# A change to a kernel

A Trainium2 kernel in raw Bass. Each change is traced through the code before it is run; then its result is given, and at the end why.

## The inputs

From the reference program:

~~~python
kernel_name = 'mk_conv_preact_d2_conv_nchw64_r2_44e20b'
~~~

The reference program's inputs, by name, type and shape:

~~~text
x: float32 [2, 32, 48, 48]
L0_conv_W1: float32 [16, 32]
L0_conv_b1: float32 [16]
L0_conv_a1: float32 [1]
L0_conv_W2: float32 [16, 32]
L0_conv_b2: float32 [16]
L0_conv_a2: float32 [1]
L0_conv_Wa: float32 [32, 32]
L0_conv_ba: float32 [32]
L0_conv_aa: float32 [1]
L0_conv_Wd: float32 [32, 32, 3, 3]
L0_conv_bd: float32 [32]
~~~

## The kernel

This version passes the check below. Parts that the changes do not touch are left out, as marked.

~~~python
from contextlib import ExitStack
import concourse.bass as bass
import concourse.mybir as mybir
import numpy as np
F32 = mybir.dt.float32
F32R = mybir.dt.float32r
ALU = mybir.AluOpType
ACT = mybir.ActivationFunctionType
AX = mybir.AxisListType
B, C, H, W = 2, 32, 48, 48
CR = C // 2
Q = H * W
HL, WL = H // 2, W // 2
L = HL * WL
HALF = L // 2
ROWS = 8
CHUNK = ROWS * W
NCH = Q // CHUNK
QUARTER = Q // 4
REFQ = L // 4
GN_EPS = 1e-5
NORM_EPS = 1e-4
SOFTMAX_SCALE = 10.0
TPC = 3
JW = W // TPC
NT = B * NCH * TPC
NG = B * NCH
LAG = 3
FILL = TPC * LAG
KP = WL + 1
PT = (HL + 2) * KP + 2
KROWS = 5
KB = 5
KEYS = [KROWS * KP] * 4 + [(HL - 4 * KROWS) * KP]
ZT = [1, 2, 3, 4, 5, 0]
P0, P1, P2, P3, P4, P5, PAIR0, Z1 = (0, 3), 6, 9, 12, 15, 18, (21, 24), 27
NTILES = 30
SLOT = [None, P1, P2, P3, P4, P5]
SUMS = {"pair0": 0, "z1": 3, "pair2": 6, "z2": 7, "z3": 12, "pair4": 15, "z4": 16}
SUMS_EVERY = {"pair0": 1, "z1": 1, "pair2": 2, "z2": 2, "z3": 1, "pair4": 2, "z4": 2}
NSUMS = 21
NTILE_EDGES = 3
NPOOL_EDGES = NTILE_EDGES
SUMS_FOR = [6, 12, 15, 21, 21, 21]
GP = W + 2
P_W1, P_W2, P_WA, P_WD = 0, 96, 192, 288
P_B1, P_B2, P_BA, P_A1, P_A2, P_AA, P_BD = 576, 577, 578, 579, 580, 581, 582
NP = 584
F_W1, F_WA, NF = 0, 96, 96 + 4 * C
HALFQ = Q // 2
BLOCKS = NCH + 2
SHIFTS = [(0, 3), (-1, 3), (1, 2)]
IM2COL = len(SHIFTS) + 3
EMPTIES = {"mean": "dve", "bias_2": "dve", "bias_1": "dve", "bias_a": "dve", "conv2": "dve", "conv1": "dve", "emb": "dve", "ek": "dve", "norm": "dve", "inorm": "dve", "zn": "act", "d1": "dve",
           "d2": "dve"}
BEFORE = [
# ... lines 57 to 59 left out
SPREAD = [
# ... lines 61 to 67 left out
SPLIT_LEAD = 10
def stages(b, *names):
    return [(name, b, i) for name, n in names for i in range(n)]
def side_jobs():
    before = [(name, 0, k) for name, parts in BEFORE for k in parts]
# ... lines 73 to 80 left out
def sums_done(b, name, jb):
    return NSUMS * b + SUMS[name] + SUMS_EVERY[name] * jb + 1
def program(nc, x, params, dct, x1_copy, out):
    before, gaps, behind = side_jobs()
# ... lines 85 to 91 left out
    def emptied(n):
        eng = EMPTIES[plan[n][0]]
        return eng, sum(EMPTIES[name] == eng for name, _, _ in plan[:n + 1])
    with ExitStack() as ctx:
        def sb(name, shape, dt=F32):
            return ctx.enter_context(nc.sbuf_tensor(name, shape, dt))
        def pb(name, shape):
            return ctx.enter_context(nc.psum_tensor(name, shape, F32))
        def sem(name):
            return ctx.enter_context(nc.semaphore(name))
        def sems(name, n=B):
            return [sem(f"{name}{i}") for i in range(n)]
        ident = sb("ident", [128, 128])
# ... lines 105 to 120 left out
        sign = sb("sign", [128, 3])
# ... lines 122 to 129 left out
        nt = sb("nt", [128, NTILES, PT])
        yh = sb("yh", [128, KB, CHUNK], F32R)
        yl = sb("yl", [128, KB, CHUNK], F32R)
        kh = [sb(f"kh{b}", [128, KB, 128], F32R) for b in range(B)]
        kl = [sb(f"kl{b}", [128, KB, 128], F32R) for b in range(B)]
        wdf = sb("wdf", [128, 128])
        wdh = sb("wdh", [128, 128], F32R)
        wdl = sb("wdl", [128, 128], F32R)
        th = sb("th", [128, CHUNK], F32R)
        tl = sb("tl", [128, CHUNK], F32R)
        vim = sb("vim", [128, Q])
        v2 = sb("v2", [128, Q])
        mh = sb("mh", [128, 2, CHUNK], F32R)
# ... lines 143 to 153 left out
        with ExitStack() as over:
            def tmp(name, shape, dt=F32):
                return over.enter_context(nc.sbuf_tensor(name, shape, dt))
# ... lines 157 to 172 left out
        res = [sb(f"res{b}", [2 * H, C // 2 * W]) for b in range(B)]
        ps = pb("ps", [128, 2, 512])
        zt = pb("zt", [128, 2, 512])
        yt = pb("yt", [128, 512])
        pd = pb("pd", [128, 512])
        pm = pb("pm", [128, 2, 512])
        s_par = sem("params_in")
        s_wdin = sem("output_weights_in")
# ... lines 181 to 189 left out
        s_tiles = sem("tile_edges_zeroed")
# ... lines 191 to 207 left out
        s_sign = sem("slope_signs")
        s_zero = sem("operands_zeroed")
        s_khi = sem("embed_high")
        s_wd = sem("output_weights_split")
        s_var = sems("variance")
        s_root = sems("inverse_root")
        s_x2 = sems("ref_x")
# ... lines 215 to 232 left out
        s_pn = sem("softmax")
        s_add = sem("row_sums")
        s_zt = sem("sums_turned")
        s_yh = sem("sums_high")
        s_yl = sem("sums_low")
        s_mb = sem("values_block_done")
        s_th = sem("values_high")
        s_tl = sem("values_low")
        s_wdm = sem("output_taps_done")
        s_fin = sem("x1_chunk")
        s_var2 = sems("variance2")
        s_root2 = sems("inverse_root2")
# ... lines 245 to 249 left out
        def F(ap):
            return ap.bitcast(F32)
        def bank(n):
            if n < nbefore:
                return (pm[:, 0, :], pm[:, 1, :], yt[:, :], pd[:, :])[n % 4]
            return pm[:, n % 2, :]
        def wait_emptied(eng, name, b, i):
            who, count = emptied(misc_no[name, b, i])
            eng.wait_ge(s_free[who], count)
        def group(eng, name, b, i):
            n = misc_no[name, b, i]
            eng.wait_ge(s_mf, n + 1)
            return bank(n)
        def strided(ap, start, *dims):
            return bass.AP(ap.tensor, ap.offset + start, [list(ap.ap[0])] + [list(d) for d in dims])
        def place_free(eng):
            eng.wait_ge(s_mf, misc_no["ek", B - 1, 1] + 1)
            for t in range(NCH):
                eng.wait_ge(s_mim[t], 16 * IM2COL * B)
            eng.wait_ge(s_wim[B - 1], 16 * IM2COL)
        def perform(jobs, handlers):
            for name, b, i in jobs:
                if name in handlers:
                    handlers[name](b, i)
        def x1(b):
            return v2[64 + C * b:64 + C * (b + 1), :]
        def scores_of(t):
            return zt if t < FILL and t % 2 else ps
        def tile_of(g, jb):
            b, t = g // NCH, g % NCH
            return (SLOT[t] if t else P0[b]) + jb
        def keys_at(tile, row, n, shift=0):
            at = (row + 1) * KP + 1 + shift
            return nt[:, tile, at:at + n]
        def chunk_rows(src, t, col=0, width=W):
            return strided(src, W * t + col, (W * NCH, ROWS), (1, width))
        def by_column_group(chunk):
            return strided(chunk, 0, (JW, ROWS), (JW * ROWS, TPC), (1, JW))
        def in_column_groups(src, t):
            return strided(src, CHUNK * t, (W, ROWS), (JW, TPC), (1, JW))
        def turned(bank, rows, dh=0, col=0, width=W):
            return strided(bank[0:rows, :], GP * (1 + dh) + 1 + col, (GP, ROWS), (1, width))
        @block.sync
        def _(sp):
            def load_x(b, quarters):
                src = x[b].rearrange("c h w -> c (h w)")
                if b:
                    sp.wait_ge(s_mf, misc_no["conv1", b - 1, ROWS - 1] + 1)
                for r in quarters:
                    sp.dma_start(x4[b][C * r:C * (r + 1), :],
                                 src[:, QUARTER * r:QUARTER * (r + 1)]).then_inc(s_x4[b], 16)
            def load_copies(b):
                if b:
                    sp.wait_ge(s_xl[b - 1], 2)
                for k in range(3):
                    sp.dma_start(x3f[C * k:C * (k + 1), :],
                                 x[b].rearrange("c h w -> c (h w)")).then_inc(s_x3[b], 16)
# ... lines 307 to 319 left out
            def ref_patches(b):
                sp.wait_ge(s_const, 6)
                sp.wait_ge(s_wimg[b], 1)
                if b:
                    sp.wait_ge(s_w[b - 1], 2)
                im2col(wimg, 1, WL, L, wim, wim8, slice(0, L), s_wim[b])
            def match_patches(b):
                sp.wait_ge(s_const, 6)
                sp.wait_ge(s_mimg[b], 1)
                for t in range(NCH):
                    if b:
                        sp.wait_ge(s_split, NCH * (b - 1) + t + 1)
                    im2col(mimg, 1 + CHUNK * t, CHUNK, CHUNK, vim, v2 if b or t else None, slice(CHUNK * t, CHUNK * (t + 1)), s_mim[t])
            def output_weights():
                sp.wait_ge(s_wdin, 1)
                for u in range(2):
                    for v in range(2):
                        for si in range(u + 1):
                            for sj in range(v + 1):
                                tap = 3 * (0 if si else u + 1) + (0 if sj else v + 1)
                                k, n = C * (2 * u + v), C * (2 * si + sj)
                                sp.dma_start(wdf[k:k + C, n:n + C],
                                             params[0:C, P_WD + C * tap:P_WD + C * (tap + 1)]).then_inc(s_wdin, 16)
            load_x(0, range(2))
            output_weights()
            load_copies(0)
            for b in range(B):
                sp.dma_start(x1(b), x[b].rearrange("c h w -> c (h w)")).then_inc(s_xin[b], 16)
            sp.dma_start(cosm[:, :], dct).then_inc(s_cos, 16)
            ref_patches(0)
            load_x(1, range(4))
            match_patches(0)
            load_copies(1)
            ref_patches(1)
            match_patches(1)
            for b in range(B):
                sp.wait_ge(s_fin, 4 * NCH * (b + 1))
                sp.dma_start(x1_copy[b], x1(b)).then_inc(s_x1out[b], 16)
                sp.wait_ge(s_x1out[b], 16)
                place_free(sp)
                pairs = x1_copy[b].rearrange("(p t) (h w) -> t h p w", t=2, w=W)
                for t in range(2):
                    dst = xr[b][H * t:H * (t + 1), :].rearrange("h (p w) -> h p w", w=W)
                    sp.dma_start(dst, pairs[t]).then_inc(s_xr[b], 16)
            for b in range(B):
                for i in range(2):
                    wait_emptied(sp, "d2", b, i)
                    dst = out[b].rearrange("(g p t) k l -> g t k p l", g=2, t=2)
                    for t in range(2):
# ... lines 369 to 372 left out
        def _(pool):
            chain = [0]
            def link(ins):
                chain[0] += 1
                ins.then_inc(pool_chain, 1)
                pool.wait_ge(pool_chain, chain[0])
# ... lines 379 to 387 left out
            def zeros():
                pool.memset(wdf[:, :], 0.0).then_inc(s_wdin, 1)
# ... lines 390 to 400 left out
            def inverse_root(m, half, var_ready, ready):
                pool.wait_ge(var_ready, 1)
                pool.tensor_tensor(m[:, 3:4], m[:, 1:2], half, ALU.pow).then_inc(ready, 1)
                pool.wait_ge(ready, 1)
            def mean(b, _):
                inverse_root(gm[b][:, :], mhalf[:, :], s_var[b], s_root[b])
            def squares(b, _):
# ... lines 408 to 412 left out
                src = wimg[32:64, 0:n]
                pool.tensor_tensor(sq[32:64, 1:1 + n], src, src, ALU.mult).then_inc(s_sqp[b], 1)
                pool.wait_ge(s_sqp[b], 1)
                pool.wait_ge(s_sq[b], 2)
# ... lines 417 to 419 left out
            def output_weights():
                pool.wait_ge(s_wdin, 1 + 16 * 9)
                pool.wait_ge(s_sign, 1)
                link(pool.tensor_tensor(wdf[:, :], wdf[:, :], sign[:, 2:3].to_broadcast([128, 128]), ALU.mult))
                link(pool.tensor_copy(wdh[:, :], wdf[:, :]))
                pool.tensor_tensor(wdl[:, :], wdf[:, :], F(wdh[:, :]), ALU.subtract).then_inc(s_wd, 1)
            def inverse_norms(b, _):
                wait_emptied(pool, "norm", b, 0)
                pool.tensor_tensor(nrm[:, 6:12], nrm[:, 0:6], mhalf[0:96, 0:1].to_broadcast([96, 6]),
                                   ALU.pow).then_inc(s_inv[b], 1)
                pool.wait_ge(s_inv[b], 1)
            def query_low(b, i):
# ... lines 432 to 437 left out
                low = by_column_group(mr[32:48, k, :])
                pool.tensor_tensor(low, in_column_groups(v2[32:48, :], i), F(low), ALU.subtract).then_inc(s_split, 1)
                pool.wait_ge(s_split, g + 1)
            def total(b, name, jb, dst, to, one, row1, other, row2, rows):
                n = KP * rows - 1
                pool.tensor_tensor(nt[:, dst, (to + 1) * KP + 1:(to + 1) * KP + 1 + n],
                                   nt[:, one, (row1 + 1) * KP + 1:(row1 + 1) * KP + 1 + n],
                                   nt[:, other, (row2 + 1) * KP + 1:(row2 + 1) * KP + 1 + n],
                                   ALU.add).then_inc(s_add, 1)
                pool.wait_ge(s_add, sums_done(b, name, jb))
            def row_sums(g, jb):
                b, t = g // NCH, g % NCH
                if t == 0:
                    return
                pool.wait_ge(s_pn, TPC * g + jb + 1)
                if t == 1:
                    total(b, "pair0", jb, PAIR0[b] + jb, -1, P0[b] + jb, -1, P1 + jb, 0, HL + 1)
                elif t == 2:
                    if b:
                        pool.wait_ge(s_zt, KB * (NCH * (b - 1) + 1))
                    total(b, "z1", jb, Z1 + jb, 0, PAIR0[b] + jb, -1, P2 + jb, 1, HL)
                elif t == 3:
                    if b and jb == 0:
                        pool.wait_ge(s_zt, KB * (NCH * (b - 1) + 5))
                        pool.memset(nt[:, P1:P5, 0:KP], 0.0).then_inc(s_edge, 1)
                        pool.wait_ge(s_edge, b)
                    total(b, "pair2", jb, P2 + jb, -1, P2 + jb, -1, P3 + jb, 0, HL + 1)
                    total(b, "z2", jb, P1 + jb, -1, P2 + jb, 0, P1 + jb, -1, HL)
                elif t == 4:
                    total(b, "z3", jb, P2 + jb, -1, P2 + jb, -1, P4 + jb, 1, HL)
                elif t == 5:
                    total(b, "pair4", jb, P4 + jb, -1, P4 + jb, -1, P5 + jb, 0, HL + 1)
                    total(b, "z4", jb, P3 + jb, -1, P4 + jb, 0, P3 + jb, -1, HL)
            def deviation(b, i):
                rows = slice(64 + C * b, 64 + C * (b + 1))
                inverse_root(mv2[rows, :], mhalf[rows, :], s_var2[b], s_root2[b])
# ... lines 474 to 477 left out
            output_weights()
            pool.wait_ge(s_wd, 1)
            for s in range(steps):
                if s < NT:
                    row_sums(s // TPC, s % TPC)
                for n in range(3):
                    perform(gaps.get((s, n), []), handlers)
            perform(behind, handlers)
        @block.tensor
        def _(pe):
            def misc(name, b, i):
                n = misc_no[name, b, i]
                if n < nbefore:
                    if n >= 4:
                        wait_emptied(pe, *plan[n - 4])
                else:
                    wait_emptied(pe, *plan[max(n - 2, nbefore - 1)])
                return bank(n)
            def mean(b, _):
                pe.wait_ge(s_stat[b], 1)
                if b == 0:
                    pe.wait_ge(s_comb, 1)
                o = misc("mean", b, 0)
                nc.tensor.matmul(o[:, 0:2], comb[:, :, :].rearrange("p q c -> p (q c)"), mv[:, :], start=True,
                                 stop=True).then_inc(s_mf, 1)
            def bias_2(b, _):
                pe.wait_ge(s_wb2[b], 1)
                o = misc("bias_2", b, 0)
                nc.tensor.matmul(o[0:96, 0:1], wb2[:, 0, :], gm[b][:, 2:3], start=True, stop=True).then_inc(s_mf, 1)
            def bias_1(b, _):
                if b == 0:
                    pe.wait_ge(s_wb1, 1)
                else:
                    pe.wait_ge(s_wsf[b], 2)
                o = misc("bias_1", b, 0)
                w = wb1[0:C, 0, :] if b == 0 else wsf[0:C, F_W1:F_W1 + 96]
                nc.tensor.matmul(o[0:96, 0:1], w, gm[b][0:C, 0:1], start=True, stop=True).then_inc(s_mf, 1)
            def bias_a(b, _):
                pe.wait_ge(s_wsf[b], 1)
                o = misc("bias_a", b, 0)
                nc.tensor.matmul(o[:, 0:1], wsf[0:C, F_WA:F_WA + 4 * C], gm[b][0:C, 0:1], start=True,
                                 stop=True).then_inc(s_mf, 1)
# ... lines 520 to 550 left out
                last.then_inc(s_mf, 1)
            def embed_turned(b, i):
                wait_emptied(pe, "emb", b, 1)
                o = misc("ek", b, i)
                for k, blk in enumerate(range(4) if i == 0 else range(4, 5)):
                    n, at = KEYS[blk], KROWS * KP * blk
                    last = nc.tensor.transpose(o[0:n, 128 * k:128 * (k + 1)], emb[:, at:at + n], ident[:, :])
                last.then_inc(s_mf, 1)
            def norm(b, _):
                pe.wait_ge(s_sv[b], 1)
                pe.wait_ge(s_const, 2)
                o = misc("norm", b, 0)
                for n in range(6):
                    last = nc.tensor.matmul(o[0:96, n:n + 1], sv[:, 96 * n:96 * (n + 1)], ones[0:96, 0:1], start=True,
                                            stop=True)
                last.then_inc(s_mf, 1)
            def inverse_norms(b, i):
                pe.wait_ge(s_inv[b], 1)
                o = misc("inorm", b, i)
                for n in range(3):
                    last = nc.tensor.matmul(o[:, 96 * n:96 * (n + 1)],
                                            nrm[:, 6 + 3 * i + n:7 + 3 * i + n].to_broadcast([96, 128]), ident[0:96, 0:96],
                                            start=True, stop=True)
                last.then_inc(s_mf, 1)
# ... lines 575 to 589 left out
            def turn(k, blk):
                b, i = k // NCH, k % NCH
                n, r = KEYS[blk], KROWS * blk
                m = KB * k + blk
                if blk == 0:
                    pe.wait_ge(s_add, NSUMS * b + SUMS_FOR[i])
                if m >= 2:
                    pe.wait_ge(s_yl, m - 1)
                else:
                    pe.wait_ge(s_ex, FILL)
                sources = ([(Z1, 0, 0)], [(P1, -1, 0)], [(P2, -1, 0)], [(P3, -1, 0)],
                           [(P4, -1, 0), (P0[b], 1, -1)], [(PAIR0[b], 0, 0), (P5, -1, 1)])[i]
                work = [(place + jb, dr, dh, JW * jb + dj, -dj) for place, dr, dh in sources
                        for jb in range(TPC) for dj in (0, -1, 1)]
                for at, (tile, dr, dh, col, shift) in enumerate(work):
                    last = nc.tensor.matmul(turned(zt[:, m % 2, :], n, dh, col, JW), keys_at(tile, r + dr, n, shift),
                                            ident[:, :], start=at == 0, stop=at == len(work) - 1, is_transpose=True,
                                            skip_group_check=True)
                last.then_inc(s_zt, 1)
            def values(k, blk):
                b, n = k // NCH, KEYS[blk]
                pe.wait_ge(s_yl, KB * k + blk + 1)
                if blk == 0:
                    if k % NCH == 0:
                        wait_emptied(pe, "ek", b, 1)
                    if k:
                        pe.wait_ge(s_tl, k)
                for at, (e, y) in enumerate(((kh, yh), (kh, yl), (kl, yh))):
                    last = nc.tensor.matmul(yt[:, 0:CHUNK], e[b][0:n, blk, :], y[0:n, blk, :],
                                            start=blk == 0 and at == 0, stop=blk == KB - 1 and at == 2)
                last.then_inc(s_mb, 1)
            def taps(k):
                pe.wait_ge(s_tl, k + 1)
                if k == 0:
                    pe.wait_ge(s_wd, 1)
                else:
                    pe.wait_ge(s_fin, 4 * k)
                for at, (d, y) in enumerate(((wdh, th), (wdh, tl), (wdl, th))):
                    last = nc.tensor.matmul(pd[:, 0:CHUNK], d[:, :], y[:, :], start=at == 0, stop=at == 2)
                last.then_inc(s_wdm, 1)
            def x1_turned(b, i):
                part = slice(64 + C * b, 64 + C * (b + 1))
                pe.wait_ge(s_xd[b], i + 1)
                o = misc("zn", b, i)
                for k in range(16):
                    at = W * (16 * i + k)
                    last = nc.tensor.transpose(o[0:W, C * k:C * (k + 1)], xd[part, at:at + W], ident[part, part])
                last.then_inc(s_mf, 1)
# ... lines 638 to 646 left out
            def cosine_h(b, i):
                pe.wait_ge(s_cosl, 1)
                wait_emptied(pe, "d1", b, i)
                o = misc("d2", b, i)
                cols = slice(CHUNK * i, CHUNK * (i + 1))
                for n, (lhs, rhs) in enumerate(((cosh, d1h), (cosh, d1l), (cosl, d1h))):
                    last = nc.tensor.matmul(o[0:2 * H, 0:CHUNK], lhs[:, :], rhs[:, cols], start=n == 0, stop=n == 2)
                last.then_inc(s_mf, 1)
# ... lines 655 to 659 left out
            for s in range(steps):
# ... lines 661 to 669 left out
                if k >= 0 and j == 0:
                    turn(k, 1)
                if k >= 0 and j == 1:
                    if k:
                        taps(k - 1)
                    values(k, 0)
                    turn(k, 2)
                if k >= 0 and j == 2:
# ... lines 678 to 683 left out
                if k >= 0 and j == 2:
                    values(k, 3)
            values(NG - 1, 4)
            taps(NG - 1)
            perform(behind, handlers)
        @block.scalar
        def _(act):
            def zeros():
                act.wait_ge(s_const, 2)
                def zero(dst, done):
                    shape = list(dst.shape)
                    one = strided(ones[0:shape[0], :], 0, *[(0, n) for n in shape[1:]])
                    nc.scalar.activation(dst, one, ACT.Copy, scale=0.0).then_inc(done, 1)
                zero(nt[:, :, 0:KP], s_tiles)
                zero(nt[:, :, PT - KP - 2:], s_tiles)
                zero(strided(nt[:, 0, :], KP, (PT, NTILES), (KP, HL)), s_tiles)
                zero(mr[:, :, :], s_zero)
                for b in range(B):
                    zero(wr[b][:, :], s_zero)
            def x3_high(b, i):
                act.wait_ge(s_x3[b], 48)
                if b:
                    act.wait_ge(s_mf, misc_no["emb", b - 1, 1] + 1)
                cols = slice(HALFQ * i, HALFQ * (i + 1))
                nc.scalar.activation(x3[:, cols], x3f[:, cols], ACT.Copy).then_inc(s_xh[b], 1)
            def ninth_taps(b, _):
                act.wait_ge(s_const, 6)
                act.wait_ge(s_mimg[b], 1)
                at = 1 + 2 * CHUNK + SHIFTS[2][0]
                for n in range(3):
                    nc.scalar.dma_start(v2[CR * n:CR * (n + 1), 0:CHUNK],
                                        mimg[64:64 + CR, at:at + CHUNK]).then_inc(s_mim[0], 16)
            def residual(b, _):
                act.wait_ge(s_xin[b], 16)
                act.wait_ge(s_bd6, 1)
                part = slice(64 + C * b, 64 + C * (b + 1))
                nc.scalar.activation(v2[part, :], v2[part, :], ACT.Identity, bias=bd6[part, 0:1]).then_inc(s_xres[b], 1)
# ... lines 721 to 729 left out
            def embed_high(b, i):
                o = group(act, "ek", b, i)
                n, first, blocks = (KEYS[0], 0, 4) if i == 0 else (KEYS[4], 4, 1)
                nc.scalar.activation(kh[b][0:n, first:first + blocks, :],
                                     o[0:n, 0:128 * blocks].rearrange("p (k c) -> p k c", c=128),
                                     ACT.Copy).then_inc(s_khi, 1)
# ... lines 736 to 747 left out
            def squares(b, _):
                act.wait_ge(s_const, 6)
                act.wait_ge(s_wimg[b], 1)
                if b:
                    act.wait_ge(s_sv[b - 1], 1)
                n = L + 2 * WL
                nc.scalar.activation(sq[0:32, 1:1 + n], wimg[0:32, 1:1 + n], ACT.Square).then_inc(s_sq[b], 1)
                nc.scalar.activation(sq[64:96, 1:1 + n], wimg[64:96, 2:2 + n], ACT.Square).then_inc(s_sq[b], 1)
            def keys_high(b, i):
                if b == 0:
                    act.wait_ge(s_zero, 3)
                cols = slice(HALF * i, HALF * (i + 1))
                act.wait_ge(s_wsc[b], i + 1)
                nc.scalar.activation(wh[b][:, cols], wim[:, cols], ACT.Copy).then_inc(s_whi[b], 1)
                wait_emptied(act, "inorm", b, i)
                nc.scalar.activation(wr[b][0:48, cols], wim8[0:48, cols], ACT.Copy).then_inc(s_whi[b], 1)
            def exp(t):
                g, jb = t // TPC, t % TPC
                act.wait_ge(s_mx, t + 1)
                if t == 0:
                    act.wait_ge(s_tiles, NTILE_EDGES)
                if g > NCH:
                    act.wait_ge(s_zt, KB * (g - NCH + 1))
                nc.scalar.activation(strided(nt[:, tile_of(g, jb), :], KP + 1, (KP * HL // 2, 2), (KP, HL // 2), (1, WL)),
                                     strided(scores_of(t)[:, 0, :], 0, (512, 2), (WL, HL // 2), (1, WL)), ACT.Exp,
                                     bias=negm[:, t % 2:t % 2 + 1], accum_out=psm[:, t % 2:t % 2 + 1]).then_inc(s_ex, 1)
            def softmax(t):
                k = t % 2
                act.wait_ge(s_rec, t + 1)
                tile = nt[:, tile_of(t // TPC, t % TPC), KP + 1:KP + KP * HL]
                nc.scalar.activation(tile, tile, ACT.Copy, scale=rps[:, k:k + 1]).then_inc(s_pn, 1)
            def sums_high(k, blk):
                n, m = KEYS[blk], KB * k + blk
                act.wait_ge(s_zt, m + 1)
                if k:
                    act.wait_ge(s_mb, m - KB + 1)
                nc.scalar.activation(yh[0:n, blk, :].rearrange("p (h j) -> p h j", j=W), turned(zt[:, m % 2, :], n),
                                     ACT.Copy).then_inc(s_yh, 1)
            def values_high(k):
                act.wait_ge(s_mb, KB * (k + 1))
                if k:
                    act.wait_ge(s_wdm, k)
                nc.scalar.activation(th[:, :], yt[:, 0:CHUNK], ACT.Copy).then_inc(s_th, 1)
            def x1_turned(b, i):
                if i == 0:
                    if b:
                        act.wait_ge(s_mf, misc_no["d1", b - 1, 1] + 1)
                    else:
                        place_free(act)
                o = group(act, "zn", b, i)
                nc.scalar.activation(zn[:, :, 16 * i:16 * (i + 1)], o[0:W, 0:512].rearrange("w (h c) -> w c h", c=C),
                                     ACT.Copy).then_inc(s_free["act"], 1)
            def cosine_w(b, i):
                if b and i == 0:
                    act.wait_ge(s_mf, misc_no["d2", b - 1, 1] + 1)
                o = group(act, "d1", b, i)
                nc.scalar.activation(d1h[:, CHUNK * i:CHUNK * (i + 1)], o[0:2 * H, 0:CHUNK], ACT.Copy).then_inc(s_d1h, 1)
# ... lines 805 to 820 left out
            for s in range(steps):
# ... lines 822 to 828 left out
                perform(gaps.get((s, 0), []), handlers)
                if k >= 0 and j == 0:
                    sums_high(k, 0)
                    if k:
                        values_high(k - 1)
                if k >= 0 and j == 1:
                    sums_high(k, 2)
                perform(gaps.get((s, 1), []), handlers)
                if s + 1 < NT:
                    softmax(s + 1)
                if k >= 0 and j == 2:
                    sums_high(k, 4)
                perform(gaps.get((s, 2), []), handlers)
            values_high(NG - 1)
            perform(behind, handlers)
        @block.vector
        def _(dve):
            chain = [0]
            def link(ins):
                chain[0] += 1
                ins.then_inc(dve_chain, 1)
                dve.wait_ge(dve_chain, chain[0])
            def row_statistics(src, rows, stats, chunks):
                for i in chunks:
                    link(nc.vector.bn_stats(stats[rows, i, :], src[:, CHUNK * i:CHUNK * (i + 1)]))
            def variance(rows, stats, m, var_ready):
                link(nc.vector.bn_aggr(m[rows, 0:2], stats[rows, :, :]))
                nc.vector.tensor_scalar_add(m[rows, 1:2], m[rows, 1:2], GN_EPS).then_inc(var_ready, 1)
# ... lines 857 to 865 left out
            def mean(b, _):
                o = group(dve, "mean", b, 0)
                link(nc.vector.tensor_copy(gm[b][:, 0:1], o[:, 0:1]))
                link(nc.vector.scalar_tensor_tensor(out=gm[b][:, 2:3], in0=gm[b][:, 0:1], scalar=gm[b][:, 0:1],
                                                    in1=o[:, 1:2], op0=ALU.mult, op1=ALU.subtract))
                nc.vector.tensor_scalar(gm[b][:, 1:2], gm[b][:, 2:3], -1.0, GN_EPS, ALU.mult, ALU.add).then_inc(s_var[b], 1)
                dve.wait_ge(s_var[b], 1)
                nc.vector.tensor_scalar_mul(gm[b][:, 2:3], o[:, 0:1], 4.0).then_inc(s_free["dve"], 1)
            def x3_low(b, i):
                dve.wait_ge(s_xh[b], i + 1)
                part, cols = slice(C, 2 * C), slice(HALFQ * i, HALFQ * (i + 1))
                nc.vector.tensor_tensor(x3[part, cols], x3f[part, cols], F(x3[part, cols]),
                                        ALU.subtract).then_inc(s_xl[b], 1)
            def constants():
                dve.wait_ge(s_const, 1)
                quarters = strided(ident[:, :], 0, (1, C), (C, 4))
                link(nc.vector.tensor_reduce(comb1[:, :], quarters, AX.X, ALU.add))
                nc.vector.tensor_scalar_mul(comb[:, :, :], strided(comb1[:, :], 0, (0, 4), (1, C)), 0.25).then_inc(s_comb, 1)
                link(nc.vector.tensor_reduce(mask[:, :], ident[:, :].rearrange("p (q c) -> p q c", c=C), AX.X, ALU.add))
                link(nc.vector.memset(F(wsta[:, :]), 0.0))
                link(nc.vector.memset(emb[:, :], 0.0))
# ... lines 887 to 932 left out
            def biases(name, b, rows, col):
                o = group(dve, name, b, 0)
                link(nc.vector.scalar_tensor_tensor(out=bias[0:rows, col:col + 1], in0=par[0:rows, P_B1 + col:P_B1 + col + 1],
                                                    scalar=sign[0:rows, col:col + 1], in1=o[0:rows, 0:1], op0=ALU.mult,
                                                    op1=ALU.subtract))
                nc.vector.tensor_tensor(sbias[0:rows, col:col + 1], bias[0:rows, col:col + 1],
                                        par[0:rows, P_A1 + col:P_A1 + col + 1], ALU.mult).then_inc(s_free["dve"], 1)
            def edges(image, row, rows, ready):
                link(nc.vector.memset(strided(image[32:64, :], row, (row, rows)), 0.0))
                nc.vector.memset(strided(image[64:96, :], 1, (row, rows)), 0.0).then_inc(ready, 1)
# ... lines 943 to 978 left out
            def embed(b, i):
                if b and i == 0:
                    dve.wait_ge(s_mf, misc_no["ek", b - 1, 1] + 1)
                prelu("emb", b, i, 128, 2, strided(emb[:, :], HL // 2 * KP * i, (KP, HL // 2), (1, WL)))
# ... lines 983 to 990 left out
            def norms(b, _):
                o = group(dve, "norm", b, 0)
                nc.vector.tensor_scalar_max(nrm[:, 0:6], o[0:96, 0:6], NORM_EPS ** 2).then_inc(s_free["dve"], 1)
# ... lines 994 to 1009 left out
            def maximum(t):
                dve.wait_ge(s_sc, t + 1)
                nc.vector.tensor_reduce(negm[:, t % 2:t % 2 + 1], scores_of(t)[:, :, 0:HALF], AX.XY, ALU.max,
                                        negate=True).then_inc(s_mx, 1)
            def inverse_sum(t):
                k = t % 2
                dve.wait_ge(s_ex, t + 1)
                nc.vector.reciprocal(rps[:, k:k + 1], psm[:, k:k + 1]).then_inc(s_rec, 1)
            def sums_low(k, blk):
                n, m = KEYS[blk], KB * k + blk
                dve.wait_ge(s_yh, m + 1)
                if k:
                    dve.wait_ge(s_mb, m - KB + 1)
                nc.vector.tensor_tensor(yl[0:n, blk, :].rearrange("p (h j) -> p h j", j=W), turned(zt[:, m % 2, :], n),
                                        F(yh[0:n, blk, :]).rearrange("p (h j) -> p h j", j=W),
                                        ALU.subtract).then_inc(s_yl, 1)
            def values_low(k):
                dve.wait_ge(s_th, k + 1)
                if k:
                    dve.wait_ge(s_wdm, k)
                nc.vector.tensor_tensor(tl[:, :], yt[:, 0:CHUNK], F(th[:, :]), ALU.subtract).then_inc(s_tl, 1)
            def finish(k, n):
                b, t = k // NCH, ZT[k % NCH]
                if n == 0:
                    dve.wait_ge(s_wdm, k + 1)
                    if k % NCH == 0:
                        dve.wait_ge(s_xres[b], 1)
                si, sj = n // 2, n % 2
                rows = ROWS - 1 if si and t == NCH - 1 else ROWS
                cols = W - sj
                image = strided(x1(b), W * (t + si) + sj, (W * NCH, rows), (1, cols))
                tap = strided(pd[C * n:C * (n + 1), :], 0, (W, rows), (1, cols))
                nc.vector.scalar_tensor_tensor(out=image, in0=tap, scalar=1.0 / 6.0, in1=image, op0=ALU.mult,
                                               op1=ALU.add).then_inc(s_fin, 1)
                dve.wait_ge(s_fin, 4 * k + n + 1)
            def x1_rows(b):
                return slice(64 + C * b, 64 + C * (b + 1))
            def x1_statistics(b, i):
                row_statistics(x1(b), x1_rows(b), bnst2, (i,))
            def x1_deviation(b, _):
                variance(x1_rows(b), bnst2, mv2, s_var2[b])
# ... lines 1051 to 1060 left out
            def cosine_w_low(b, i):
                o = group(dve, "d1", b, i)
                dve.wait_ge(s_d1h, 2 * b + i + 1)
                cols = slice(CHUNK * i, CHUNK * (i + 1))
                nc.vector.tensor_tensor(d1l[:, cols], o[0:2 * H, 0:CHUNK], F(d1h[:, cols]),
                                        ALU.subtract).then_inc(s_free["dve"], 1)
            def cosine_split(b, _):
                if b == 0:
                    dve.wait_ge(s_cos, 16)
                    link(nc.vector.tensor_copy(cosh[:, :], cosm[:, :]))
                    nc.vector.tensor_tensor(cosl[:, :], cosm[:, :], F(cosh[:, :]), ALU.subtract).then_inc(s_cosl, 1)
            def result(b, i):
                if i == 0:
                    dve.wait_ge(s_xr[b], 16 * 2)
                o = group(dve, "d2", b, i)
                cols = slice(CHUNK * i, CHUNK * (i + 1))
                nc.vector.tensor_tensor(res[b][:, cols], o[0:2 * H, 0:CHUNK], xr[b][:, cols],
                                        ALU.add).then_inc(s_free["dve"], 1)
# ... lines 1079 to 1091 left out
            for s in range(steps):
# ... lines 1093 to 1105 left out
                    inverse_sum(s + 1)
                if k >= 0 and j == 0:
                    sums_low(k, 0)
                    if k:
                        values_low(k - 1)
                perform(gaps.get((s, 1), []), handlers)
                if k >= 0 and j == 1:
                    sums_low(k, 2)
# ... lines 1114 to 1117 left out
                        finish(k - 1, 3)
                    sums_low(k, 4)
                perform(gaps.get((s, 2), []), handlers)
            values_low(NG - 1)
            for n in range(4):
                finish(NG - 1, n)
            perform(behind, handlers)
def kernel(**inputs):
# ... lines 1126 to 1132 left out
        rows = slice(32 * r, 32 * (r + 1))
# ... lines 1134 to 1148 left out
    ins = [nc.dram_tensor(n, v.shape, F32, kind="ExternalInput").ap() for n, v in arrays.items()]
    out = nc.dram_tensor("out", (B, C, H, W), F32, kind="ExternalOutput").ap()
    x1_copy = nc.dram_tensor("x1_copy", (B, C, H * W), F32, kind="Internal").ap()
# ... lines 1152 to 1154 left out
~~~

## The check

Each version is built for the chip and then run in the instruction-level simulator with its race detector on. The run must end, and the outputs must be finite and agree with the reference within bounds. A version can fail by a data race, a semaphore race, a deadlock, NaN or inf, wrong values, a read of memory that it has not written, or a refusal by the build. The simulator fills memory that was never written with NaN and refuses most reads of bytes that still belong to an earlier tile.

## Change 1, to the kernel above

~~~diff
--- before.py
+++ after.py
@@ -33,15 +33,16 @@
 KB = 5
 KEYS = [KROWS * KP] * 4 + [(HL - 4 * KROWS) * KP]
 ZT = [1, 2, 3, 4, 5, 0]
-P0, P1, P2, P3, P4, P5, PAIR0, Z1 = (0, 3), 6, 9, 12, 15, 18, (21, 24), 27
+P0, P1, P2, P3, P4, P5, PAIR0 = 0, 3, 6, 9, 12, 15, (18, 21)
+DOWN0, UP5 = 24, 27
 NTILES = 30
-SLOT = [None, P1, P2, P3, P4, P5]
-SUMS = {"pair0": 0, "z1": 3, "pair2": 6, "z2": 7, "z3": 12, "pair4": 15, "z4": 16}
-SUMS_EVERY = {"pair0": 1, "z1": 1, "pair2": 2, "z2": 2, "z3": 1, "pair4": 2, "z4": 2}
-NSUMS = 21
-NTILE_EDGES = 3
+SLOT = [P0, P1, P2, P3, P4, P5]
+SUMS = {"pair0": 0, "z1": 3, "pair2": 6, "z2": 7, "z3": 12, "pair4": 15, "z4": 16, "z5": 21, "z0": 24}
+SUMS_EVERY = {"pair0": 1, "z1": 1, "pair2": 2, "z2": 2, "z3": 1, "pair4": 2, "z4": 2, "z5": 1, "z0": 1}
+NSUMS = 27
+NTILE_EDGES = 4
 NPOOL_EDGES = NTILE_EDGES
-SUMS_FOR = [6, 12, 15, 21, 21, 21]
+SUMS_FOR = [6, 12, 15, 21, 24, 27]
 GP = W + 2
 P_W1, P_W2, P_WA, P_WD = 0, 96, 192, 288
 P_B1, P_B2, P_BA, P_A1, P_A2, P_AA, P_BD = 576, 577, 578, 579, 580, 581, 582
@@ -133,10 +134,6 @@
         kh = [sb(f"kh{b}", [128, KB, 128], F32R) for b in range(B)]
         kl = [sb(f"kl{b}", [128, KB, 128], F32R) for b in range(B)]
         wdf = sb("wdf", [128, 128])
-        wdh = sb("wdh", [128, 128], F32R)
-        wdl = sb("wdl", [128, 128], F32R)
-        th = sb("th", [128, CHUNK], F32R)
-        tl = sb("tl", [128, CHUNK], F32R)
         vim = sb("vim", [128, Q])
         v2 = sb("v2", [128, Q])
         mh = sb("mh", [128, 2, CHUNK], F32R)
@@ -173,8 +170,7 @@
         res = [sb(f"res{b}", [2 * H, C // 2 * W]) for b in range(B)]
         ps = pb("ps", [128, 2, 512])
         zt = pb("zt", [128, 2, 512])
-        yt = pb("yt", [128, 512])
-        pd = pb("pd", [128, 512])
+        yt = pb("yt", [128, 2, 512])
         pm = pb("pm", [128, 2, 512])
         s_par = sem("params_in")
         s_wdin = sem("output_weights_in")
@@ -208,7 +204,9 @@
         s_sign = sem("slope_signs")
         s_zero = sem("operands_zeroed")
         s_khi = sem("embed_high")
-        s_wd = sem("output_weights_split")
+        s_wd = sem("output_weights_signed")
+        s_down0 = sem("row_after_shifted_in")
+        s_up5 = sem("row_before_shifted_in")
         s_var = sems("variance")
         s_root = sems("inverse_root")
         s_x2 = sems("ref_x")
@@ -235,10 +233,7 @@
         s_zt = sem("sums_turned")
         s_yh = sem("sums_high")
         s_yl = sem("sums_low")
-        s_mb = sem("values_block_done")
-        s_th = sem("values_high")
-        s_tl = sem("values_low")
-        s_wdm = sem("output_taps_done")
+        s_mb = sem("taps_block_done")
         s_fin = sem("x1_chunk")
         s_var2 = sems("variance2")
         s_root2 = sems("inverse_root2")
@@ -251,7 +246,7 @@
             return ap.bitcast(F32)
         def bank(n):
             if n < nbefore:
-                return (pm[:, 0, :], pm[:, 1, :], yt[:, :], pd[:, :])[n % 4]
+                return (pm[:, 0, :], pm[:, 1, :], yt[:, 0, :], yt[:, 1, :])[n % 4]
             return pm[:, n % 2, :]
         def wait_emptied(eng, name, b, i):
             who, count = emptied(misc_no[name, b, i])
@@ -276,8 +271,8 @@
         def scores_of(t):
             return zt if t < FILL and t % 2 else ps
         def tile_of(g, jb):
-            b, t = g // NCH, g % NCH
-            return (SLOT[t] if t else P0[b]) + jb
+            t = g % NCH
+            return SLOT[t] + jb
         def keys_at(tile, row, n, shift=0):
             at = (row + 1) * KP + 1 + shift
             return nt[:, tile, at:at + n]
@@ -287,8 +282,8 @@
             return strided(chunk, 0, (JW, ROWS), (JW * ROWS, TPC), (1, JW))
         def in_column_groups(src, t):
             return strided(src, CHUNK * t, (W, ROWS), (JW, TPC), (1, JW))
-        def turned(bank, rows, dh=0, col=0, width=W):
-            return strided(bank[0:rows, :], GP * (1 + dh) + 1 + col, (GP, ROWS), (1, width))
+        def turned(bank, rows, col=0, width=W):
+            return strided(bank[0:rows, :], 1 + col, (GP, ROWS), (1, width))
         @block.sync
         def _(sp):
             def load_x(b, quarters):
@@ -340,6 +335,18 @@
                                 k, n = C * (2 * u + v), C * (2 * si + sj)
                                 sp.dma_start(wdf[k:k + C, n:n + C],
                                              params[0:C, P_WD + C * tap:P_WD + C * (tap + 1)]).then_inc(s_wdin, 16)
+            def row_after(b):
+                for jb in range(TPC):
+                    sp.wait_ge(s_pn, TPC * NCH * b + jb + 1)
+                    if b:
+                        sp.wait_ge(s_add, sums_done(b - 1, "z5", jb))
+                    sp.dma_start(nt[0:128 - JW, DOWN0 + jb, :], nt[JW:128, P0 + jb, :]).then_inc(s_down0, 16)
+            def row_before(b):
+                for jb in range(TPC):
+                    sp.wait_ge(s_pn, TPC * (NCH * (b + 1) - 1) + jb + 1)
+                    if b:
+                        sp.wait_ge(s_add, sums_done(b - 1, "z0", jb))
+                    sp.dma_start(nt[JW:128, UP5 + jb, :], nt[0:128 - JW, P5 + jb, :]).then_inc(s_up5, 16)
             load_x(0, range(2))
             output_weights()
             load_copies(0)
@@ -349,10 +356,16 @@
             ref_patches(0)
             load_x(1, range(4))
             match_patches(0)
+            sp.wait_ge(s_tiles, NTILE_EDGES)
+            row_after(0)
             load_copies(1)
             ref_patches(1)
             match_patches(1)
+            row_before(0)
+            row_after(1)
             for b in range(B):
+                if b:
+                    row_before(b)
                 sp.wait_ge(s_fin, 4 * NCH * (b + 1))
                 sp.dma_start(x1_copy[b], x1(b)).then_inc(s_x1out[b], 16)
                 sp.wait_ge(s_x1out[b], 16)
@@ -420,9 +433,7 @@
             def output_weights():
                 pool.wait_ge(s_wdin, 1 + 16 * 9)
                 pool.wait_ge(s_sign, 1)
-                link(pool.tensor_tensor(wdf[:, :], wdf[:, :], sign[:, 2:3].to_broadcast([128, 128]), ALU.mult))
-                link(pool.tensor_copy(wdh[:, :], wdf[:, :]))
-                pool.tensor_tensor(wdl[:, :], wdf[:, :], F(wdh[:, :]), ALU.subtract).then_inc(s_wd, 1)
+                pool.tensor_tensor(wdf[:, :], wdf[:, :], sign[:, 2:3].to_broadcast([128, 128]), ALU.mult).then_inc(s_wd, 1)
             def inverse_norms(b, _):
                 wait_emptied(pool, "norm", b, 0)
                 pool.tensor_tensor(nrm[:, 6:12], nrm[:, 0:6], mhalf[0:96, 0:1].to_broadcast([96, 6]),
@@ -445,17 +456,24 @@
                                    nt[:, other, (row2 + 1) * KP + 1:(row2 + 1) * KP + 1 + n],
                                    ALU.add).then_inc(s_add, 1)
                 pool.wait_ge(s_add, sums_done(b, name, jb))
+            def wrapped_sums(b, jb):
+                for n in (2 * jb, 2 * jb + 1):
+                    name, at = ("z5", "z0")[n // TPC], n % TPC
+                    if name == "z5":
+                        total(b, "z5", at, P4 + at, -1, P4 + at, -1, DOWN0 + at, 1, HL)
+                    else:
+                        pool.wait_ge(s_up5, 16 * (TPC * b + at + 1))
+                        total(b, "z0", at, PAIR0[b] + at, 0, PAIR0[b] + at, 0, UP5 + at, -1, HL)
             def row_sums(g, jb):
                 b, t = g // NCH, g % NCH
                 if t == 0:
                     return
                 pool.wait_ge(s_pn, TPC * g + jb + 1)
                 if t == 1:
-                    total(b, "pair0", jb, PAIR0[b] + jb, -1, P0[b] + jb, -1, P1 + jb, 0, HL + 1)
+                    total(b, "pair0", jb, PAIR0[b] + jb, -1, P0 + jb, -1, P1 + jb, 0, HL + 1)
                 elif t == 2:
-                    if b:
-                        pool.wait_ge(s_zt, KB * (NCH * (b - 1) + 1))
-                    total(b, "z1", jb, Z1 + jb, 0, PAIR0[b] + jb, -1, P2 + jb, 1, HL)
+                    pool.wait_ge(s_down0, 16 * (TPC * b + jb + 1))
+                    total(b, "z1", jb, P0 + jb, 0, PAIR0[b] + jb, -1, P2 + jb, 1, HL)
                 elif t == 3:
                     if b and jb == 0:
                         pool.wait_ge(s_zt, KB * (NCH * (b - 1) + 5))
@@ -480,6 +498,8 @@
             for s in range(steps):
                 if s < NT:
                     row_sums(s // TPC, s % TPC)
+                if s >= TPC * NCH and s // TPC % NCH == 0:
+                    wrapped_sums(s // TPC // NCH - 1, s % TPC)
                 for n in range(3):
                     perform(gaps.get((s, n), []), handlers)
             perform(behind, handlers)
@@ -551,10 +571,12 @@
                 last.then_inc(s_mf, 1)
             def embed_turned(b, i):
                 wait_emptied(pe, "emb", b, 1)
+                pe.wait_ge(s_wd, 1)
                 o = misc("ek", b, i)
                 for k, blk in enumerate(range(4) if i == 0 else range(4, 5)):
                     n, at = KEYS[blk], KROWS * KP * blk
-                    last = nc.tensor.transpose(o[0:n, 128 * k:128 * (k + 1)], emb[:, at:at + n], ident[:, :])
+                    last = nc.tensor.matmul(o[0:n, 128 * k:128 * (k + 1)], emb[:, at:at + n], wdf[:, :], start=True,
+                                            stop=True)
                 last.then_inc(s_mf, 1)
             def norm(b, _):
                 pe.wait_ge(s_sv[b], 1)
@@ -597,12 +619,10 @@
                     pe.wait_ge(s_yl, m - 1)
                 else:
                     pe.wait_ge(s_ex, FILL)
-                sources = ([(Z1, 0, 0)], [(P1, -1, 0)], [(P2, -1, 0)], [(P3, -1, 0)],
-                           [(P4, -1, 0), (P0[b], 1, -1)], [(PAIR0[b], 0, 0), (P5, -1, 1)])[i]
-                work = [(place + jb, dr, dh, JW * jb + dj, -dj) for place, dr, dh in sources
-                        for jb in range(TPC) for dj in (0, -1, 1)]
-                for at, (tile, dr, dh, col, shift) in enumerate(work):
-                    last = nc.tensor.matmul(turned(zt[:, m % 2, :], n, dh, col, JW), keys_at(tile, r + dr, n, shift),
+                place, dr = ((P0, 0), (P1, -1), (P2, -1), (P3, -1), (P4, -1), (PAIR0[b], 0))[i]
+                work = [(place + jb, JW * jb + dj, -dj) for jb in range(TPC) for dj in (0, -1, 1)]
+                for at, (tile, col, shift) in enumerate(work):
+                    last = nc.tensor.matmul(turned(zt[:, m % 2, :], n, col, JW), keys_at(tile, r + dr, n, shift),
                                             ident[:, :], start=at == 0, stop=at == len(work) - 1, is_transpose=True,
                                             skip_group_check=True)
                 last.then_inc(s_zt, 1)
@@ -612,21 +632,12 @@
                 if blk == 0:
                     if k % NCH == 0:
                         wait_emptied(pe, "ek", b, 1)
-                    if k:
-                        pe.wait_ge(s_tl, k)
+                    if k >= 2:
+                        pe.wait_ge(s_fin, 4 * (k - 1))
                 for at, (e, y) in enumerate(((kh, yh), (kh, yl), (kl, yh))):
-                    last = nc.tensor.matmul(yt[:, 0:CHUNK], e[b][0:n, blk, :], y[0:n, blk, :],
+                    last = nc.tensor.matmul(yt[:, k % 2, 0:CHUNK], e[b][0:n, blk, :], y[0:n, blk, :],
                                             start=blk == 0 and at == 0, stop=blk == KB - 1 and at == 2)
                 last.then_inc(s_mb, 1)
-            def taps(k):
-                pe.wait_ge(s_tl, k + 1)
-                if k == 0:
-                    pe.wait_ge(s_wd, 1)
-                else:
-                    pe.wait_ge(s_fin, 4 * k)
-                for at, (d, y) in enumerate(((wdh, th), (wdh, tl), (wdl, th))):
-                    last = nc.tensor.matmul(pd[:, 0:CHUNK], d[:, :], y[:, :], start=at == 0, stop=at == 2)
-                last.then_inc(s_wdm, 1)
             def x1_turned(b, i):
                 part = slice(64 + C * b, 64 + C * (b + 1))
                 pe.wait_ge(s_xd[b], i + 1)
@@ -670,8 +681,6 @@
                 if k >= 0 and j == 0:
                     turn(k, 1)
                 if k >= 0 and j == 1:
-                    if k:
-                        taps(k - 1)
                     values(k, 0)
                     turn(k, 2)
                 if k >= 0 and j == 2:
@@ -684,7 +693,6 @@
                 if k >= 0 and j == 2:
                     values(k, 3)
             values(NG - 1, 4)
-            taps(NG - 1)
             perform(behind, handlers)
         @block.scalar
         def _(act):
@@ -696,7 +704,8 @@
                     nc.scalar.activation(dst, one, ACT.Copy, scale=0.0).then_inc(done, 1)
                 zero(nt[:, :, 0:KP], s_tiles)
                 zero(nt[:, :, PT - KP - 2:], s_tiles)
-                zero(strided(nt[:, 0, :], KP, (PT, NTILES), (KP, HL)), s_tiles)
+                zero(strided(nt[:, 0, :], KP, (PT, NTILES - 2 * TPC), (KP, HL)), s_tiles)
+                zero(nt[:, DOWN0:NTILES, KP:PT - KP - 2], s_tiles)
                 zero(mr[:, :, :], s_zero)
                 for b in range(B):
                     zero(wr[b][:, :], s_zero)
@@ -766,7 +775,7 @@
                 act.wait_ge(s_mx, t + 1)
                 if t == 0:
                     act.wait_ge(s_tiles, NTILE_EDGES)
-                if g > NCH:
+                if g >= NCH:
                     act.wait_ge(s_zt, KB * (g - NCH + 1))
                 nc.scalar.activation(strided(nt[:, tile_of(g, jb), :], KP + 1, (KP * HL // 2, 2), (KP, HL // 2), (1, WL)),
                                      strided(scores_of(t)[:, 0, :], 0, (512, 2), (WL, HL // 2), (1, WL)), ACT.Exp,
@@ -783,11 +792,6 @@
                     act.wait_ge(s_mb, m - KB + 1)
                 nc.scalar.activation(yh[0:n, blk, :].rearrange("p (h j) -> p h j", j=W), turned(zt[:, m % 2, :], n),
                                      ACT.Copy).then_inc(s_yh, 1)
-            def values_high(k):
-                act.wait_ge(s_mb, KB * (k + 1))
-                if k:
-                    act.wait_ge(s_wdm, k)
-                nc.scalar.activation(th[:, :], yt[:, 0:CHUNK], ACT.Copy).then_inc(s_th, 1)
             def x1_turned(b, i):
                 if i == 0:
                     if b:
@@ -829,8 +833,6 @@
                 perform(gaps.get((s, 0), []), handlers)
                 if k >= 0 and j == 0:
                     sums_high(k, 0)
-                    if k:
-                        values_high(k - 1)
                 if k >= 0 and j == 1:
                     sums_high(k, 2)
                 perform(gaps.get((s, 1), []), handlers)
@@ -839,7 +841,6 @@
                 if k >= 0 and j == 2:
                     sums_high(k, 4)
                 perform(gaps.get((s, 2), []), handlers)
-            values_high(NG - 1)
             perform(behind, handlers)
         @block.vector
         def _(dve):
@@ -1023,22 +1024,17 @@
                 nc.vector.tensor_tensor(yl[0:n, blk, :].rearrange("p (h j) -> p h j", j=W), turned(zt[:, m % 2, :], n),
                                         F(yh[0:n, blk, :]).rearrange("p (h j) -> p h j", j=W),
                                         ALU.subtract).then_inc(s_yl, 1)
-            def values_low(k):
-                dve.wait_ge(s_th, k + 1)
-                if k:
-                    dve.wait_ge(s_wdm, k)
-                nc.vector.tensor_tensor(tl[:, :], yt[:, 0:CHUNK], F(th[:, :]), ALU.subtract).then_inc(s_tl, 1)
             def finish(k, n):
                 b, t = k // NCH, ZT[k % NCH]
                 if n == 0:
-                    dve.wait_ge(s_wdm, k + 1)
+                    dve.wait_ge(s_mb, KB * (k + 1))
                     if k % NCH == 0:
                         dve.wait_ge(s_xres[b], 1)
                 si, sj = n // 2, n % 2
                 rows = ROWS - 1 if si and t == NCH - 1 else ROWS
                 cols = W - sj
                 image = strided(x1(b), W * (t + si) + sj, (W * NCH, rows), (1, cols))
-                tap = strided(pd[C * n:C * (n + 1), :], 0, (W, rows), (1, cols))
+                tap = strided(yt[C * n:C * (n + 1), k % 2, :], 0, (W, rows), (1, cols))
                 nc.vector.scalar_tensor_tensor(out=image, in0=tap, scalar=1.0 / 6.0, in1=image, op0=ALU.mult,
                                                op1=ALU.add).then_inc(s_fin, 1)
                 dve.wait_ge(s_fin, 4 * k + n + 1)
@@ -1106,8 +1102,6 @@
                     inverse_sum(s + 1)
                 if k >= 0 and j == 0:
                     sums_low(k, 0)
-                    if k:
-                        values_low(k - 1)
                 perform(gaps.get((s, 1), []), handlers)
                 if k >= 0 and j == 1:
                     sums_low(k, 2)
@@ -1118,7 +1112,6 @@
                         finish(k - 1, 3)
                     sums_low(k, 4)
                 perform(gaps.get((s, 2), []), handlers)
-            values_low(NG - 1)
             for n in range(4):
                 finish(NG - 1, n)
             perform(behind, handlers)
~~~

### Trace

1. Hunks in order.
 - Constants: P0 becomes one slot group 0-2, PAIR0 = (18, 21), DOWN0 = 24, UP5 = 27, Z1 is gone, NSUMS = 27, four tile-edge zeros, new SUMS_FOR.
 - Buffers: wdh, wdl, th and tl are gone. `pd` folds into `yt` as two banks.
 - Semaphores: s_th, s_tl and s_wdm are gone. s_down0 and s_up5 are new, one semaphore each.
 - Helpers: `bank`, `tile_of`, and `turned` without dh.
 - SP: `row_after` and `row_before`, each three SBUF to SBUF DMAs per image.
 - Pool: `output_weights` shortened; `wrapped_sums` added; z1 goes to P0.
 - PE: `embed_turned` multiplies by wdf; `turn` has one source; `values` alternates yt banks; `taps` is removed.
 - ACT: zeros, the exp guard, values_high removed.
 - DVE: values_low removed; `finish` reads yt.

2. Algebra of the folded weights. Before, kh was embᵀ, yt was emb·y and pd was wdfᵀ·emb·y. Now kh is embᵀ·wdf, so yt = khᵀ·y = wdfᵀ·emb·y. That is the same value. Four fp32 products with `start=True` land in disjoint 128-column ranges of one bank. The Trainium skill's PSUM page says first_mm clears bits and not data, and nothing accumulates across them, so the values stand. `pe.wait_ge(s_wd, 1)` orders the signed wdf. Whether Pool reaches `output_weights` before something that waits on a later PE job depends on BEFORE and the left-out lines; not guessed.

3. yt banks. values(0) uses bank 0, values(1) bank 1. values(2) waits `s_fin` 4, which is finish(0, 3); values(11) waits 40, which is finish(9, 3). finish(k) waits `s_mb` 5(k+1), so every block of k is in. Bank k%2 is free before reuse, and the DVE reads the bank that PE is not writing. Removed waits on s_tl, s_wdm and s_th left with their producers.

4. Tile slots across images. g = 6 rewrites P0. `g >= NCH` waits s_zt 5, the end of turn(0), which reads z1 in P0. g = 7 waits 10 for P1, and g = 11 waits 30 for P5. The memset of P1:P5 row edges at g = 9 waits s_zt 25, the end of turn(4), the reader of z5 in P4. PAIR0 is separate per image. These reuses are guarded.

5. Sum counts. For b = 0 the counts through z4 reach 21. At s = 18, `wrapped_sums` does z5 at 0 and 1 (22, 23). At s = 19 it does z5 at 2 and z0 at 0 (24, 25), and at s = 20 z0 at 1 and 2 (26, 27). sums_done gives the same numbers. turn(4) waits 24 and turn(5) waits 27. For b = 1 the steps are 36 to 38, where s//3 = 12 and 12 % 6 = 0. The final count is 54.

6. Shifted rows. A query partition is 16h + j. The old dh = -1 put P0's row h+1 at h. `nt[0:112, DOWN0+jb] <- nt[16:128, P0+jb]` does that, and UP5 is the mirror. The remaining 16 partitions must be zero: the fourth `zero` covers columns 25 to 624 of tiles 24 to 29, and the first two cover 0 to 24 and 625 to 651. The third covers tiles 0 to 23. So every byte has a writer, and `sp.wait_ge(s_tiles, NTILE_EDGES)` orders the DMAs behind them. Rows -1 and 1 in the z0 and z5 totals match the old dr values.

7. Queue order on SP. row_after(0) waits for s_pn 3 before load_copies(1). Whether a b = 1 job in an early gap needs those copies lies in SPREAD, left out. Before row_before(1), SP passes s_fin 24 and place_free; finish(5) needs nothing from UP5 of b = 1, so no cycle shows in the printed lines.

8. Semaphore counting of the new DMAs. SP runs `wait_ge(s_pn, 1)`, DMA 0, `wait_ge(s_pn, 2)`, DMA 1, `wait_ge(s_pn, 3)`, DMA 2, all with `.then_inc(s_down0, 16)`. Pool runs `wait_ge(s_down0, 16)` at g = 2, jb = 0, then 32, then 48. Can the value 16 come from anything other than DMA 0? Pool's wait stands behind s_pn ≥ 7, and SP needs only s_pn ≥ 3 to have issued all three. Between DMA 0 and DMA 1 SP waits on softmax counts only, never on s_down0, and no softmax depends on DMA 0. So all three can be in flight together.

9. Is queue order enough for that? The Trainium skill's DMA page says that completion is not FIFO per issuing engine, that each of up to 16 DMA engines adds its own +1, and that two DMAs in flight sharing a semaphore can let an intermediate wait pass before the first has landed. 112 partitions use 16 engines, so some engines of DMA 0 and some of DMA 1 can sum to 16. The waits at 16 and 32 can therefore be met by different increments; only 48 is exact.

10. Consequence at the consumer. After the 16, z1 writes P0+0 while DMA 0 may still read nt[16:128, P0+0]. The first symptom at the wait itself is the mixed increments; the overlap follows from it. The same shape is in `row_before`: three DMAs share s_up5, guarded by s_pn 16, 17 and 18, while `wrapped_sums` waits 16, 32 and 48. z0 at 0 could add UP5 bytes not yet landed. For b = 1, row_after issues after s_add 22, which is behind the wait for 48, so the images do not mix; inside the second image 64 and 80 are ambiguous again.

11. Comparison with the waits already printed: `s_x3` is waited at 48 after three DMAs, `s_wdin` at 145 after nine, `s_xr` at 32 after two, each the full total. The partial waits on s_down0 and s_up5 are a new pattern here.

12. Weighing. Algebra, slots, sum counts, zeroing and PSUM banks close. The unseen job lists leave a small deadlock risk. The firm finding is the intermediate wait on s_down0 with three DMAs unordered among themselves, met first at g = 2, with s_up5 behind it. The forecast is a semaphore race; if the detector took one queue's DMAs as ordered, the version would likely pass.

Verdict before the run: it fails with a semaphore race (chance of passing: 27 in 100).

### Result

The version failed with a semaphore race.

~~~text
SemaphoreRace: Pool (I-325) waits for semaphore $150 row_after_shifted_in >= 16, which can be met by SP (I-120) (incremented it to 16) and also by SP (I-124) (incremented it to 48): on hardware the wait may pass after either.
~~~

## Trying a fix

Steps 8 to 10 found it: Pool I-325 waits for 16, while SP I-124's DMA, whose increment made 48, is in flight beside I-120's. Waiting for each image's full total, 48 then 96, is exact; `s_up5` has the same slip.

~~~diff
--- before.py
+++ after.py
@@ -463,5 +463,5 @@
                         total(b, "z5", at, P4 + at, -1, P4 + at, -1, DOWN0 + at, 1, HL)
                     else:
-                        pool.wait_ge(s_up5, 16 * (TPC * b + at + 1))
+                        pool.wait_ge(s_up5, 16 * TPC * (b + 1))
                         total(b, "z0", at, PAIR0[b] + at, 0, PAIR0[b] + at, 0, UP5 + at, -1, HL)
             def row_sums(g, jb):
@@ -473,5 +473,5 @@
                     total(b, "pair0", jb, PAIR0[b] + jb, -1, P0 + jb, -1, P1 + jb, 0, HL + 1)
                 elif t == 2:
-                    pool.wait_ge(s_down0, 16 * (TPC * b + jb + 1))
+                    pool.wait_ge(s_down0, 16 * TPC * (b + 1))
                     total(b, "z1", jb, P0 + jb, 0, PAIR0[b] + jb, -1, P2 + jb, 1, HL)
                 elif t == 3:
~~~

The totals need every DMA of their image. The second image's increments follow `s_add` 22 or 25, hence Pool's first wait for 48. Pool now waits for all three DMAs, but these need softmax counts up to 3, 18, 21 and 36 and sums already queued ahead, so no cycle shows. No semaphore or space is added. A fault after I-325, such as one in the second image's reuse of tiles or in a left-out job's queue order, remains the main risk. Chance of passing: 83 in 100.

The patched version passed the check.

The run confirms that waiting for the full total removes the race. The patched version was not run on a chip. The patch cures the fault, with more order than needed: z1 at 0 and z0 at 0 now also wait for the second and third DMA of their image, so that overlap is given up. The `s_up5` hunk rests on the code, since no run tested it alone. The printed lines show no other partial wait of this kind to mend.

## Why change 1 failed

The deciding rule comes from the Trainium skill's DMA page: each participating DMA engine posts its own +1, and completion is not FIFO per issuing engine. The wait could therefore pass before DMA 0 had landed, so a chip could be harmed too (not run). The first kernel had no such DMAs: `turn` placed the neighbouring row itself through `dh`.

The trace in hindsight. Steps 8 and 9 decided it, and their counts hold. Step 6 is false in "The third covers tiles 0 to 23" as the ground for "So every byte has a writer": that `zero` writes 24 pad columns per tile (25, 50, up to 600), while exp or Pool's sums write the rest. Its conclusion about DOWN0 and UP5 stands on the first two calls and the fourth. Step 8 says too much in "no softmax depends on DMA 0": from g = 6 on, `exp` waits for `s_zt`, whose turn needs z1 and so the wait on `s_down0`. It holds for the softmax counts 2 and 3 that SP waits for between the three DMAs of the first image, and the argument needs only those. Step 10's second fault, on `s_up5`, is real by the code and absent from the patched version. The patched version also settles, for the simulator, the deadlock doubts of steps 2 and 7, which rested on left-out job lists, along with the algebra and slot reuse.

To carry over. When a change adds several DMAs that share one semaphore, check whether any wait asks for less than the total of those that can be in flight; such a partial wait does not identify which DMA landed.
